# A change to a kernel

A Trainium2 kernel in raw Bass. Each change is traced through the code before it is run; then its result is given, and at the end why.

## The inputs

From the reference program:

~~~python
kernel_name = 'mk_seq_preln_d1_jaxref_r4_0e1c33'
~~~

The reference program's inputs, by name, type and shape:

~~~text
L0_attn_x: float32 [4, 2048, 256]
L0_attn_Wq: float32 [256, 256]
L0_attn_Wm: float32 [256, 256]
L0_attn_W1: float32 [256, 512]
L0_attn_W2: float32 [512, 256]
L0_attn_g1: float32 [256]
L0_attn_b1: float32 [256]
L0_attn_g2: float32 [256]
L0_attn_b2: float32 [256]
L0_ffn_sim_matrix: float32 [256, 8]
L0_ffn_gates: float32 [8]
L0_ffn_q_proj: float32 [8, 256, 128]
L0_ffn_k_proj: float32 [8, 256, 128]
L0_ffn_v_proj: float32 [8, 256, 128]
L0_ffn_o_proj: float32 [8, 128, 256]
~~~

## The kernel

This version passes the check below. Parts that the changes do not touch are left out, as marked.

~~~python
from contextlib import ExitStack
import concourse.bass as bass
from concourse import mybir
ALU = mybir.AluOpType
ACT = mybir.ActivationFunctionType
F32 = mybir.dt.float32
F32R = mybir.dt.float32r
AX_X = mybir.AxisListType.X
P = 128
TILES = 4
BLOCK = P * TILES
LN_EPS = 1e-5
ATTN_EPS = 1e-6
# ... lines 14 to 45 left out
    def __init__(self, sem, per, ahead=0):
        self.sem, self.per, self.ahead = sem, per, ahead
    def at(self, n, k=None):
        return value((n + self.ahead) * self.per + (self.per if k is None else k))
    def grant(self, eng):
        eng.sem_inc(self.sem, self.ahead * self.per)
def settle(eng, paces):
    eng.sem_inc(paces[eng.engine])
# ... lines 54 to 81 left out
def stage1(nc, t, d):
    B, NB, C = d["B"], d["NB"], d["C"]
    H = 8
    with ExitStack() as st:
# ... lines 86 to 168 left out
        paces = {e.engine: c.sem(f"pace_{k}") for k, e in enumerate((nc.sync, nc.gpsimd, nc.vector, nc.scalar))}
        with nc.Block() as block:
            @block.sync
            def _(sp):
# ... lines 173 to 185 left out
                def load_x(blk):
                    before = blk.plus(-2)
                    sp.wait_ge(h_ready.sem, h_ready.at(before.s))
                    settle(sp, paces)
                    sp.wait_ge(base_ready.sem, base_ready.at(before.s))
                    settle(sp, paces)
                    sp.dma_start(x[:, blk.par, :, :], rows(x2d, blk, C)).then_inc(x_in[blk.par].sem, 16)
                def store_base(blk):
                    sp.wait_ge(base_ready.sem, base_ready.at(blk.s))
                    settle(sp, paces)
                    sp.dma_start(rows(base2d, blk, C), base[:, blk.par, :, :]).then_inc(base_out[blk.par].sem, 16)
                def store_feat(blk):
                    sp.wait_ge(feat_ready.sem, feat_ready.at(blk.s))
                    settle(sp, paces)
# ... lines 200 to 227 left out
                settle(sp, paces)
            @block.gpsimd
            def _(pool):
# ... lines 231 to 235 left out
                pool.memset(t["minus_one"][:, :], -1.0).then_inc(consts, 1)
# ... lines 237 to 243 left out
                def row_scales(blk):
# ... lines 245 to 249 left out
                    settle(pool, paces)
                    pool.tensor_scalar(ve[:, p, :], mv[:, p, :, 1], LN_EPS, None, ALU.add).then_inc(pool_small.sem, 1)
                    pool.tensor_scalar(negmu[:, p, :], mv[:, p, :, 0], -1.0, None, ALU.mult).then_inc(pool_small.sem, 1)
                    pool.wait_ge(pool_small.sem, pool_small.at(blk.s, 1))
                    pool.tensor_tensor(rstd[:, p, :], ve[:, p, :], t["minus_half"][:, 0:TILES], ALU.pow).then_inc(pool_small.sem, 1)
                    pool.wait_ge(pool_small.sem, pool_small.at(blk.s, 3))
                    settle(pool, paces)
                    pool.tensor_scalar(rstd1[:, p, :], rstd[:, p, :], 1.0, None, ALU.add).then_inc(pool_small.sem, 1)
# ... lines 258 to 263 left out
                pool.tensor_tensor(simn[:, 1, :], simn[:, 0, :], t["half"][:, 0:8], ALU.pow).then_inc(gate_pool, 1)
# ... lines 265 to 267 left out
                pool.tensor_tensor(simn[:, 2, :], simn[:, 0, :], t["minus_one"][:, 0:8], ALU.pow).then_inc(gate_pool, 1)
                pool.wait_ge(gate_act, 1)
                pool.tensor_scalar(gates[:, 0, :], gates[:, 1, :], 1.0, None, ALU.add).then_inc(gate_pool, 1)
                pool.wait_ge(gate_pool, 4)
                pool.tensor_tensor(t["sig"][:, :], gates[:, 0, :], t["minus_one"][:, 0:8], ALU.pow).then_inc(gate_pool, 1)
                row_scales(first.plus(2))
                wqkv_raw, wo_raw = w_raw[:, 0:6 * d["E"] * d["D"]], w_raw[:, 6 * d["E"] * d["D"]:]
                def body(blk):
                    pool.wait_ge(feat_ready.sem, feat_ready.at(blk.s))
                    if blk.j == 0:
                        pool.wait_ge(ks_done.sem, ks_done.at(blk.b - 1))
                        settle(pool, paces)
                        pool.tensor_copy(fsum[:, :, :], feat[:, blk.par, :, :]).then_inc(summed.sem, 1)
                    else:
                        pool.wait_ge(summed.sem, summed.at(blk.s - 1))
                        pool.tensor_tensor(fsum[:, :, :], fsum[:, :, :], feat[:, blk.par, :, :], ALU.add).then_inc(summed.sem, 1)
# ... lines 284 to 286 left out
                    settle(pool, paces)
# ... lines 288 to 298 left out
            def _(dve):
# ... lines 300 to 304 left out
                def moments(blk):
# ... lines 306 to 310 left out
                    settle(dve, paces)
# ... lines 312 to 326 left out
                def features(blk):
# ... lines 328 to 331 left out
                    for bank in range(2):
                        dve.wait_ge(exp_ready.sem, exp_ready.at(blk.s, bank + 1))
                        dve.scalar_tensor_tensor(out=feat[:, blk.par, 2 * bank:2 * bank + 2, :],
                                                 in0=q[:, blk.par, 2 * bank:2 * bank + 2, :], scalar=0.0,
                                                 in1=expneg[:, bank, :, :], op0=ALU.max, op1=ALU.add).then_inc(feat_ready.sem, 1)
# ... lines 337 to 390 left out
            def _(act):
# ... lines 392 to 426 left out
                def body(blk):
# ... lines 428 to 442 left out
                    if blk.j == NB - 1:
# ... lines 444 to 447 left out
                        settle(act, paces)
                        act.wait_ge(fold_hi.sem, fold_hi.at(blk.b))
                        settle(act, paces)
                        act.wait_ge(fold_lo.sem, fold_lo.at(blk.b))
                        settle(act, paces)
# ... lines 453 to 460 left out
            def _(pe):
# ... lines 462 to 475 left out
                        pe.wait_ge(lo_ready.sem, lo_ready.at(blk.s, half + 1))
                    for i in range(TILES):
                        cols = slice(i * P, (i + 1) * P)
                        last = product(pe, qp[i // 2][:, i % 2, :],
                                       [((hT_hi[:, hf, cols], hT_lo[:, hf, cols]), (wq_hi[:, hf, :], wq_lo[:, hf, :]))
                                        for hf in range(2)])
                        if i % 2:
                            last.then_inc(q_done.sem, 1)
                first = Blk(0, 0, B, NB)
                pe.wait_ge(consts, 11)
                pe.wait_ge(wq_split, 3)
                for half in range(2):
                    last = pe.matmul(misc[0][:, 0:8], ones[:, :], simsq[:, half, :], start=(half == 0), stop=(half == 1))
                last.then_inc(gate_pe, 1)
                transposes(first)
                project_q(first)
                transposes(first.plus(1))
                project_q(first.plus(1))
                def values_keys(blk, tiles):
                    for i in tiles:
                        pe.wait_ge(feat_ready.sem, feat_ready.at(blk.s, i // 2 + 1))
                        for half in range(2):
                            last = pe.matmul(kvp[half][:, 0, :], q[:, blk.par, i, half * P:(half + 1) * P], feat[:, blk.par, i, :],
                                             start=(blk.j == 0 and i == 0), stop=(blk.j == NB - 1 and i == TILES - 1))
                    return last
                def fold(blk):
                    pe.wait_ge(summed.sem, summed.at(blk.s))
                    pe.wait_ge(fold_lo.sem, fold_lo.at(blk.b - 1))
                    for i in range(TILES):
                        last = pe.matmul(misc[0][:, 0:C], ones[:, :], fsum[:, i, :], start=(i == 0), stop=(i == TILES - 1))
                    last.then_inc(ks_done.sem, 1)
                    pe.wait_ge(kv_masked.sem, kv_masked.at(blk.b))
                    for half in range(2):
                        last = pe.matmul(misc[1][:, half * C:(half + 1) * C], kvT[:, half, :], wm[:, half, :], start=True, stop=True)
                    last.then_inc(g_done.sem, 1)
                    for nh in range(2):
                        for half in range(2):
                            last = pe.matmul(kvp[0][:, nh, half * P:(half + 1) * P], wm[:, half, nh * P:(nh + 1) * P],
                                             kvT[:, half, :], start=True, stop=True)
                    last.then_inc(gT_done.sem, 1)
                def fold_hidden(blk):
                    pe.wait_ge(gT_copied.sem, gT_copied.at(blk.b))
                    pe.wait_ge(ks_copied.sem, ks_copied.at(blk.b))
                    pe.wait_ge(fold_lo.sem, fold_lo.at(blk.b, 1))
                    for half in range(2):
                        for nh in range(2):
                            last = pe.matmul(misc[half][:, :], gT[:, nh, half * P:(half + 1) * P], w1[:, nh, :],
                                             start=(nh == 0), stop=(nh == 1))
                        last.then_inc(gw_done.sem, 1)
                def body(blk):
                    after = blk.plus(2)
                    values_keys(blk, (0, 1))
                    if after is not None:
                        transposes(after)
                    last = values_keys(blk, (2, 3))
                    last.then_inc(kv_read.sem, 1)
                    if blk.j == NB - 1:
                        fold(blk)
                    if after is not None:
                        project_q(after)
# ... lines 536 to 545 stand in the diff
    B, NB, C, E, D = d["B"], d["NB"], d["C"], d["E"], d["D"]
    W3 = 3 * D
    CH = TILES * E
    with ExitStack() as st:
        c = Ctx(nc, st, "b_")
        feat = c.sb("feat", [P, 2, TILES, C])
        base = c.sb("base", [P, 2, TILES, C])
        ksum = c.sb("ksum", [P, C])
        g_hi = c.sb("g_hi", [P, 2, C], F32R)
        g_lo = c.sb("g_lo", [P, 2, C], F32R)
        gw_hi = c.sb("gw_hi", [P, 2, 2 * C], F32R)
        gw_lo = c.sb("gw_lo", [P, 2, 2 * C], F32R)
        den = c.sb("den", [P, 2, TILES * 8])
        z = c.sb("z", [P, TILES * 8])
        fz = c.sb("fz", [P, TILES, C])
        fT_hi = c.sb("fT_hi", [P, 2, BLOCK], F32R)
        fT_lo = c.sb("fT_lo", [P, 2, BLOCK], F32R)
        hid_hi = c.sb("hid_hi", [P, 4, BLOCK], F32R)
        hid_lo = c.sb("hid_lo", [P, 4, BLOCK], F32R)
        g1b = c.sb("g1b", [P, C])
        g2b = c.sb("g2b", [P, C])
        b1b = c.sb("b1b", [P, C])
        b2b = c.sb("b2b", [P, C])
        b12 = c.sb("b12", [P, C])
        stats = c.sb("stats", [P, 3, TILES, 6])
        mv = c.sb("mv", [P, 3, TILES, 2])
        ve = c.sb("ve", [P, 3, TILES])
        rstd = c.sb("rstd", [P, 3, TILES])
        negmu = c.sb("negmu", [P, TILES])
        negmur = c.sb("negmur", [P, TILES])
        nrm = c.sb("nrm", [P, 4, TILES])
        rnorm = c.sb("rnorm", [P, TILES])
        u = c.sb("u", [P, TILES, C])
        x1 = c.sb("x1", [P, 2, TILES, C])
        h2 = c.sb("h2", [P, TILES, C])
        h2T_hi = c.sb("h2T_hi", [P, 2, 2, BLOCK], F32R)
        h2T_lo = c.sb("h2T_lo", [P, 2, 2, BLOCK], F32R)
        lg = c.sb("lg", [P, TILES, E])
        logit = c.sb("logit", [P, TILES, E])
        above = c.sb("above", [P, TILES, E, E])
        atleast = c.sb("atleast", [P, TILES, E, E])
        before = c.sb("before", [P, E, E])
        notbefore = c.sb("notbefore", [P, E, E])
        rank = c.sb("rank", [P, TILES, E])
        top = c.sb("top", [P, 3, TILES])
        fallback = c.sb("fallback", [P, TILES, E])
        positive = c.sb("positive", [P, TILES, E])
        mask = c.sb("mask", [P, 2, TILES, E])
        gated = c.sb("gated", [P, TILES, E])
        expo = c.sb("expo", [P, 2, TILES, E])
        halves = c.sb("halves", [P, TILES, 6])
        total = c.sb("total", [P, 2, TILES])
        route = c.sb("route", [P, 2, TILES, E])
        acc = c.sb("acc", [P, TILES, W3])
        v_hi = c.sb("v_hi", [P, 2, TILES, D], F32R)
        v_lo = c.sb("v_lo", [P, 2, TILES, D], F32R)
        qk_hi = c.sb("qk_hi", [P, 2, 2, BLOCK], F32R)
        qk_lo = c.sb("qk_lo", [P, 2, 2, BLOCK], F32R)
        F = [c.ps(f"F{i}", [P, BLOCK]) for i in range(4)]
        X = [c.ps(f"X{i}", [P, W3]) for i in range(4)]
# ... lines 606 to 610 left out
        fold_in = c.flag("fold_in", 16 * 4)
        prod_ready = c.flag("prod_ready", 1)
        den_ready = c.flag("den_ready", 1)
        z_steps = c.flag("z_steps", 2)
# ... lines 615 to 618 left out
        f_lo = c.flag("f_lo", 2)
# ... lines 620 to 662 left out
        paces = {e.engine: c.sem(f"pace_{k}") for k, e in enumerate((nc.sync, nc.gpsimd, nc.vector))}
        with nc.Block() as block:
            @block.sync
            def _(sp):
# ... lines 667 to 674 left out
                def load_fold(b):
                    r = bass.ds(value(b * P), P)
                    sp.dma_start(g_hi[:, :, :].bitcast(F32).rearrange("p h n -> p (h n)"), t["g_hi"][r, :]).then_inc(fold_in.sem, 16)
                    sp.dma_start(g_lo[:, :, :].bitcast(F32).rearrange("p h n -> p (h n)"), t["g_lo"][r, :]).then_inc(fold_in.sem, 16)
                    sp.dma_start(gw_hi[:, :, :].bitcast(F32).rearrange("p h n -> p (h n)"), t["gw_hi"][r, :]).then_inc(fold_in.sem, 16)
                    sp.dma_start(gw_lo[:, :, :].bitcast(F32).rearrange("p h n -> p (h n)"), t["gw_lo"][r, :]).then_inc(fold_in.sem, 16)
# ... lines 681 to 687 left out
                    sp.dma_start(dst[:, :], t[name].partition_broadcast(P)).then_inc(setup_in, 16)
                def body(blk):
                    nxt, after = blk.plus(1), blk.plus(2)
                    if after is not None:
                        sp.wait_ge(fz_ready.sem, fz_ready.at(blk.s))
                        settle(sp, paces)
                        load_feat(after)
                        sp.wait_ge(res_ready.sem, res_ready.at(blk.s))
                        settle(sp, paces)
                        load_base(after)
                    if blk.j == NB - 2 and after is not None:
                        sp.wait_ge(prod_ready.sem, prod_ready.at(nxt.s))
                        settle(sp, paces)
                        load_ksum(after.b)
                        sp.wait_ge(hid_done.sem, hid_done.at(nxt.s))
                        settle(sp, paces)
                        load_fold(after.b)
                    sp.wait_ge(v_lo_ready.sem, v_lo_ready.at(blk.s))
                    settle(sp, paces)
                    sp.dma_start(rows(t["v_hi"], blk, D), v_hi[:, blk.par, :, :].bitcast(F32)).then_inc(v_out[blk.par].sem, 16)
                    sp.dma_start(rows(t["v_lo"], blk, D), v_lo[:, blk.par, :, :].bitcast(F32)).then_inc(v_out[blk.par].sem, 16)
                    cols = bass.ds(value(blk.s * BLOCK), BLOCK)
                    for name, src, ready in (("T_hi", qk_hi, qk_hi_ready), ("T_lo", qk_lo, qk_lo_ready)):
                        sp.wait_ge(ready.sem, ready.at(blk.s))
                        settle(sp, paces)
                        for i, w in enumerate("qk"):
                            sp.dma_start(t[w + name][:, cols], src[:, blk.par, i, :].bitcast(F32)).then_inc(qk_out[blk.par].sem, 16)
                    if nxt is not None:
                        store_front(nxt)
                def store_front(blk):
                    sp.wait_ge(x1_steps.sem, x1_steps.at(blk.s))
                    settle(sp, paces)
                    sp.dma_start(rows(t["x1"], blk, C), x1[:, blk.par, :, :]).then_inc(x1_out[blk.par].sem, 16)
                    sp.wait_ge(route_ready.sem, route_ready.at(blk.s))
                    settle(sp, paces)
                    sp.dma_start(rows(t["route"], blk, E), route[:, blk.par, :, :]).then_inc(route_out[blk.par].sem, 16)
                store_front(first)
                loop_blocks(sp, B, NB, body)
                for par in range(2):
                    for g in (x1_out, route_out, v_out, qk_out):
                        sp.wait_ge(g[par].sem, g[par].at(turns - 1))
                        settle(sp, paces)
            @block.gpsimd
            def _(pool):
                v_lo_ready.grant(pool)
                route_ready.grant(pool)
                pool.memset(before[:, :, :], 1.0).then_inc(setup, 1)
                pool.wait_ge(setup, 1)
                pool.affine_select(out=before[:, :, :], in_=before[:, :, :], compare_op=ALU.is_gt, fill=0.0, base=0,
                                   pattern=[[1, E], [-1, E]], channel_multiplier=0).then_inc(setup, 1)
                pool.wait_ge(setup, 2)
                pool.tensor_scalar(notbefore[:, :, :], before[:, :, :], -1.0, 1.0, ALU.mult, ALU.add).then_inc(setup, 1)
                pool.wait_ge(setup_in, 64)
                pool.tensor_tensor(b12[:, :], b1b[:, :], b2b[:, :], ALU.add).then_inc(setup, 1)
                pool.wait_ge(setup, 4)
                def ksum_product(blk):
                    pool.wait_ge(feat_in[blk.par].sem, feat_in[blk.par].at(blk.turn))
                    pool.wait_ge(ks_in.sem, ks_in.at(blk.b))
                    if not (isinstance(blk.s, int) and blk.s == 0):
                        pool.wait_ge(f_transposed.sem, f_transposed.at(blk.s - 1))
# ... lines 748 to 759 stand in the diff
                def residual(blk):
                    pool.wait_ge(base_in[blk.par].sem, base_in[blk.par].at(blk.turn))
                    pool.wait_ge(x1_out[blk.par].sem, x1_out[blk.par].at(blk.turn - 1))
                    pool.tensor_tensor(x1[:, blk.par, :, :], base[:, blk.par, :, :],
                                       b12[:, :].unsqueeze(1).to_broadcast([P, TILES, C]), ALU.add).then_inc(res_ready.sem, 1)
                def rstds(blk, n):
                    pool.wait_ge(mv_ready.sem, mv_ready.at(blk.s, (n + 1) * TILES))
                    settle(pool, paces)
                    pool.tensor_scalar(ve[:, n, :], mv[:, n, :, 1], LN_EPS, None, ALU.add).then_inc(rstd_steps.sem, 1)
                    pool.wait_ge(rstd_steps.sem, rstd_steps.at(blk.s, 2 * n + 1))
                    pool.tensor_tensor(rstd[:, n, :], ve[:, n, :], t["minus_half"][:, 0:TILES], ALU.pow).then_inc(rstd_steps.sem, 1)
                def x1_scales(blk):
                    pool.wait_ge(rstd_steps.sem, rstd_steps.at(blk.s))
                    settle(pool, paces)
                    pool.tensor_scalar(negmu[:, :], mv[:, 2, :, 0], -1.0, None, ALU.mult).then_inc(h2_steps.sem, 1)
                    pool.wait_ge(h2_steps.sem, h2_steps.at(blk.s, 1))
                    pool.tensor_tensor(negmur[:, :], negmu[:, :], rstd[:, 2, :], ALU.mult).then_inc(h2_steps.sem, 1)
                    pool.tensor_scalar(nrm[:, 0, :], mv[:, 2, :, 1], float(C), None, ALU.mult).then_inc(rn_steps.sem, 1)
                    pool.wait_ge(rn_steps.sem, rn_steps.at(blk.s, 1))
                    pool.tensor_tensor(nrm[:, 1, :], nrm[:, 0, :], t["half"][:, 0:TILES], ALU.pow).then_inc(rn_steps.sem, 1)
                    pool.wait_ge(rn_steps.sem, rn_steps.at(blk.s, 2))
                    pool.tensor_tensor(nrm[:, 2, :], nrm[:, 1, :], rstd[:, 2, :], ALU.mult).then_inc(rn_steps.sem, 1)
                    pool.wait_ge(rn_steps.sem, rn_steps.at(blk.s, 3))
                    settle(pool, paces)
                    pool.tensor_scalar(nrm[:, 3, :], nrm[:, 2, :], NORM_EPS, None, ALU.max).then_inc(rn_steps.sem, 1)
                    pool.wait_ge(rn_steps.sem, rn_steps.at(blk.s, 4))
                    pool.tensor_tensor(rnorm[:, :], nrm[:, 3, :], t["minus_one"][:, 0:TILES], ALU.pow).then_inc(rn_steps.sem, 1)
                def routing(blk):
                    p = blk.par
                    pool.wait_ge(expo_ready.sem, expo_ready.at(blk.s))
                    pool.wait_ge(mask_ready.sem, mask_ready.at(blk.s))
                    pool.tensor_tensor(expo[:, 1, :, :], expo[:, 0, :, :], mask[:, p, :, :], ALU.mult).then_inc(route_steps.sem, 1)
                    pool.wait_ge(route_steps.sem, route_steps.at(blk.s, 1))
                    pool.tensor_tensor(halves[:, :, 0:4], expo[:, 1, :, 0:4], expo[:, 1, :, 4:8], ALU.add).then_inc(route_steps.sem, 1)
                    pool.wait_ge(route_steps.sem, route_steps.at(blk.s, 2))
                    pool.tensor_tensor(halves[:, :, 4:6], halves[:, :, 0:2], halves[:, :, 2:4], ALU.add).then_inc(route_steps.sem, 1)
                    pool.wait_ge(route_steps.sem, route_steps.at(blk.s, 3))
                    pool.tensor_tensor(total[:, 0, :], halves[:, :, 4], halves[:, :, 5], ALU.add).then_inc(route_steps.sem, 1)
                    pool.wait_ge(route_steps.sem, route_steps.at(blk.s, 4))
                    pool.tensor_tensor(total[:, 1, :], total[:, 0, :], t["minus_one"][:, 0:TILES], ALU.pow).then_inc(route_steps.sem, 1)
                    pool.wait_ge(route_steps.sem, route_steps.at(blk.s, 5))
                    pool.wait_ge(route_out[p].sem, route_out[p].at(blk.turn - 1))
                    pool.tensor_tensor(route[:, p, :, :], expo[:, 1, :, :],
                                       total[:, 1, :].unsqueeze(2).to_broadcast([P, TILES, E]), ALU.mult).then_inc(route_ready.sem, 1)
                def v_low(blk, i):
                    p = blk.par
                    if i == 0:
                        pool.wait_ge(v_out[p].sem, v_out[p].at(blk.turn - 1))
                    pool.wait_ge(v_hi_ready.sem, v_hi_ready.at(blk.s, i + 1))
                    pool.tensor_tensor(v_lo[:, p, i, :], acc[:, i, 2 * D:], v_hi[:, p, i, :].bitcast(F32),
                                       ALU.subtract).then_inc(v_lo_ready.sem, 1)
                ksum_product(first)
                normalise_feat(first)
                residual(first)
                ksum_product(first.plus(1))
                normalise_feat(first.plus(1))
                for n in range(3):
                    rstds(first, n)
                x1_scales(first)
# ... lines 819 to 843 left out
                    for half in range(2):
                        act.wait_ge(f_transposed.sem, f_transposed.at(blk.s, half + 1))
                        act.activation(fT_hi[:, half, :], F[half][:, :], ACT.Copy).then_inc(f_hi.sem, 1)
                def hidden_high(blk, k):
                    act.wait_ge(hid_done.sem, hid_done.at(blk.s, k + 1))
                    act.activation(hid_hi[:, k, :], F[k % 2][:, :], ACT.Relu).then_inc(h_hi.sem, 1)
                def normalise_x1(blk):
                    act.wait_ge(h2_steps.sem, h2_steps.at(blk.s))
                    act.wait_ge(x1_steps.sem, x1_steps.at(blk.s))
                    for i in range(TILES):
                        act.activation(h2[:, i, :], x1[:, blk.par, i, :], ACT.Identity, scale=rstd[:, 2, i:i + 1],
                                       bias=negmur[:, i:i + 1]).then_inc(h2_ready.sem, 1)
                def h2_high(blk):
                    for half in range(2):
                        act.wait_ge(h2_transposed.sem, h2_transposed.at(blk.s, half + 1))
                        act.activation(h2T_hi[:, blk.par, half, :], F[2 + half][:, :], ACT.Copy).then_inc(h2_hi.sem, 1)
                def gate_exp(blk):
                    act.wait_ge(expo_in.sem, expo_in.at(blk.s))
                    act.activation(expo[:, 0, :, :], gated[:, :, :], ACT.Exp).then_inc(expo_ready.sem, 1)
                def v_high(blk, i):
                    act.wait_ge(combined.sem, combined.at(blk.s, last_of_tile(i) + 1))
                    if i == 0:
                        act.wait_ge(v_out[blk.par].sem, v_out[blk.par].at(blk.turn - 1))
                    act.activation(v_hi[:, blk.par, i, :], acc[:, i, 2 * D:], ACT.Copy).then_inc(v_hi_ready.sem, 1)
                def qk_high(blk):
                    act.wait_ge(qk_out[blk.par].sem, qk_out[blk.par].at(blk.turn - 1))
                    act.wait_ge(qk_transposed.sem, qk_transposed.at(blk.s))
                    for k in range(2):
                        act.activation(qk_hi[:, blk.par, k, :], F[2 + k][:, :], ACT.Copy).then_inc(qk_hi_ready.sem, 1)
                f_high(first)
                for k in range(4):
                    hidden_high(first, k)
                normalise_x1(first)
                h2_high(first)
                f_high(first.plus(1))
                gate_exp(first)
                def body(blk):
                    nxt, after = blk.plus(1), blk.plus(2)
                    if nxt is not None:
                        for k in range(4):
                            hidden_high(nxt, k)
                        normalise_x1(nxt)
                    v_high(blk, 0)
                    v_high(blk, 1)
                    if nxt is not None:
                        h2_high(nxt)
                        gate_exp(nxt)
                    v_high(blk, 2)
                    v_high(blk, 3)
                    if after is not None:
                        f_high(after)
                    qk_high(blk)
                loop_blocks(act, B, NB, body)
            @block.vector
            def _(dve):
                combined.grant(dve)
                qk_lo_ready.grant(dve)
                msg = [F[2 + i // 2][:, (i % 2) * C:(i % 2 + 1) * C] for i in range(TILES)]
                mlp = [F[i // 2][:, (i % 2) * C:(i % 2 + 1) * C] for i in range(TILES)]
                def denominators(blk):
# ... lines 904 to 909 stand in the diff
                                      ALU.subtract).then_inc(f_lo.sem, 1)
                def moments(blk, n, i):
                    if n == 0:
                        dve.wait_ge(msg_done.sem, msg_done.at(blk.s, i // 2 + 1))
                    elif n == 1:
                        dve.wait_ge(mlp_done.sem, mlp_done.at(blk.s, i // 2 + 1))
                    else:
                        dve.wait_ge(x1_steps.sem, x1_steps.at(blk.s, TILES + i + 1))
                    src = (msg[i], mlp[i], x1[:, blk.par, i, :])[n]
                    dve.bn_stats(stats[:, n, i, :], src).then_inc(st_ready.sem, 1)
                def gather(blk, n):
                    dve.wait_ge(st_ready.sem, st_ready.at(blk.s, (n + 1) * TILES))
                    settle(dve, paces)
                    for i in range(TILES):
                        dve.bn_aggr(mv[:, n, i, :], stats[:, n, i, :]).then_inc(mv_ready.sem, 1)
                def centre(blk, n, i):
                    dve.wait_ge(mv_ready.sem, mv_ready.at(blk.s, n * TILES + i + 1))
                    dve.scalar_tensor_tensor(out=u[:, i, :], in0=(msg, mlp)[n][i], scalar=mv[:, n, i, 0:1],
                                             in1=(g1b, g2b)[n][:, :], op0=ALU.subtract, op1=ALU.mult).then_inc(u_ready.sem, 1)
                def add_norm(blk, n, i):
                    dve.wait_ge(u_ready.sem, u_ready.at(blk.s, n * TILES + i + 1))
                    dve.wait_ge(rstd_steps.sem, rstd_steps.at(blk.s, 2 * n + 2))
                    if n == 0:
                        dve.wait_ge(res_ready.sem, res_ready.at(blk.s))
                    else:
                        dve.wait_ge(x1_steps.sem, x1_steps.at(blk.s, i + 1))
                    dve.scalar_tensor_tensor(out=x1[:, blk.par, i, :], in0=u[:, i, :], scalar=rstd[:, n, i:i + 1],
                                             in1=x1[:, blk.par, i, :], op0=ALU.mult, op1=ALU.add).then_inc(x1_steps.sem, 1)
                def hidden_low(blk, k):
                    dve.wait_ge(h_hi.sem, h_hi.at(blk.s, k + 1))
                    dve.scalar_tensor_tensor(out=hid_lo[:, k, :], in0=F[k % 2][:, :], scalar=0.0,
                                             in1=hid_hi[:, k, :].bitcast(F32), op0=ALU.max, op1=ALU.subtract).then_inc(h_lo.sem, 1)
                def h2_low(blk, half):
                    dve.wait_ge(h2_hi.sem, h2_hi.at(blk.s, half + 1))
                    dve.tensor_tensor(h2T_lo[:, blk.par, half, :], F[2 + half][:, :], h2T_hi[:, blk.par, half, :].bitcast(F32),
                                      ALU.subtract).then_inc(h2_lo.sem, 1)
                def logits(blk):
                    dve.wait_ge(rn_steps.sem, rn_steps.at(blk.s))
                    for bank in range(2):
                        dve.wait_ge(lg_done.sem, lg_done.at(blk.s, bank + 1))
                        dve.tensor_tensor(lg[:, 2 * bank:2 * bank + 2, :],
                                          F[bank][:, :].rearrange("p (t n) -> p t n", t=2)[:, :, 0:E],
                                          rnorm[:, 2 * bank:2 * bank + 2].unsqueeze(2).to_broadcast([P, 2, E]),
                                          ALU.mult).then_inc(lg_ready.sem, 1)
                def router(blk, part):
                    p = blk.par
                    def per_tile(a):
                        return a.unsqueeze(2).to_broadcast([P, TILES, E])
                    def pairs(a):
                        return a.rearrange("p t e j -> p t (e j)")
                    def order(a):
                        return a[:, :, :].rearrange("p e j -> p (e j)").unsqueeze(1).to_broadcast([P, TILES, E * E])
                    def step(k, ins):
                        ins.then_inc(gate_steps.sem, 1)
                        dve.wait_ge(gate_steps.sem, gate_steps.at(blk.s, k))
                    lj = logit[:, :, :].unsqueeze(2).to_broadcast([P, TILES, E, E])
                    le = logit[:, :, :].unsqueeze(3).to_broadcast([P, TILES, E, E])
                    if part == 0:
                        dve.wait_ge(lg_ready.sem, lg_ready.at(blk.s))
                        step(1, dve.tensor_tensor(logit[:, :, :], lg[:, :, :],
# ... lines 970 to 977 left out
                    if part == 2:
                        dve.wait_ge(pair_steps.sem, pair_steps.at(blk.s, 4))
                        dve.tensor_tensor(pairs(above), pairs(above), pairs(atleast), ALU.add).then_inc(pair_steps.sem, 1)
# ... lines 981 to 984 left out
                        dve.tensor_reduce(rank[:, :, :], above[:, :, :, :], AX_X, ALU.add).then_inc(gate_steps.sem, 1)
# ... lines 986 to 995 left out
                def combine(blk, k):
# ... lines 997 to 1005 left out
                    else:
                        dve.wait_ge(combined.sem, combined.at(blk.s, k - 1))
                        dve.scalar_tensor_tensor(out=acc[:, i, :], in0=X[k % 4][:, :], scalar=m, in1=acc[:, i, :],
                                                 op0=ALU.mult, op1=ALU.add).then_inc(combined.sem, 1)
# ... lines 1010 to 1014 left out
                def front(blk, k):
                    for bank in at(DVE_AT, "msg_moments", k):
# ... lines 1017 to 1019 left out
                            gather(blk, 0)
                    for n in at(DVE_AT, "hidden_low", k):
                        hidden_low(blk, n)
                    for i in at(DVE_AT, "msg_centre", k):
                        centre(blk, 0, i)
                    for i in at(DVE_AT, "msg_add", k):
                        add_norm(blk, 0, i)
                    for i in at(DVE_AT, "mlp_moments", k):
                        moments(blk, 1, i)
                        if i == TILES - 1:
                            gather(blk, 1)
                    for i in at(DVE_AT, "mlp_centre", k):
                        centre(blk, 1, i)
                    for i in at(DVE_AT, "mlp_add", k):
                        add_norm(blk, 1, i)
                    for i in at(DVE_AT, "x1_moments", k):
                        moments(blk, 2, i)
                        if i == TILES - 1:
                            gather(blk, 2)
                    for half in at(DVE_AT, "h2_low", k):
                        h2_low(blk, half)
                    if at(DVE_AT, "logits", k):
                        logits(blk)
                    for part in at(DVE_AT, "router", k):
                        router(blk, part)
                dve.wait_ge(setup, 4)
                denominators(first)
                f_low(first, 0)
                f_low(first, 1)
                denominators(first.plus(1))
                for k in range(CH):
                    front(first, k)
                f_low(first.plus(1), 0)
                f_low(first.plus(1), 1)
                def body(blk):
                    nxt, after = blk.plus(1), blk.plus(2)
                    for k in range(CH):
                        if nxt is not None:
                            front(nxt, k)
                        if at(DVE_AT, "denominators", k) and after is not None:
                            denominators(after)
                        combine(blk, k)
                    if after is not None:
                        f_low(after, 0)
                        f_low(after, 1)
                    dve.wait_ge(qk_out[blk.par].sem, qk_out[blk.par].at(blk.turn - 1))
                    qk_low(blk)
                loop_blocks(dve, B, NB, body)
            @block.tensor
            def _(pe):
                qk_transposed.grant(pe)
                ident = t["ident"]
                def split(hi, lo, *at):
                    return hi[(slice(None), *at)], lo[(slice(None), *at)]
                def f_transpose(blk):
                    if not (isinstance(blk.s, int) and blk.s == 0):
                        pe.wait_ge(lg_ready.sem, lg_ready.at(blk.s - 1))
                    pe.wait_ge(fz_ready.sem, fz_ready.at(blk.s))
                    for half in range(2):
                        for i in range(TILES):
                            last = pe.transpose(F[half][:, i * P:(i + 1) * P], fz[:, i, half * P:(half + 1) * P], ident[:, :])
                        last.then_inc(f_transposed.sem, 1)
                def message(blk, bank):
                    pe.wait_ge(f_lo.sem, f_lo.at(blk.s))
                    pe.wait_ge(fold_in.sem, fold_in.at(blk.b))
                    for i in (2 * bank, 2 * bank + 1):
                        cols = slice(i * P, (i + 1) * P)
                        last = product(pe, F[2 + i // 2][:, (i % 2) * C:(i % 2 + 1) * C],
                                       [(split(fT_hi, fT_lo, hf, cols), split(g_hi, g_lo, hf)) for hf in range(2)])
                    last.then_inc(msg_done.sem, 1)
                def hidden(blk, k):
                    if k >= 2:
                        pe.wait_ge(h_lo.sem, h_lo.at(blk.s, k - 1))
                    cols = slice(k * P, (k + 1) * P)
                    product(pe, F[k % 2][:, :], [(split(gw_hi, gw_lo, hf, cols), split(fT_hi, fT_lo, hf)) for hf in range(2)])\
                        .then_inc(hid_done.sem, 1)
                def mlp(blk, i):
                    pe.wait_ge(h_lo.sem, h_lo.at(blk.s))
                    cols = slice(i * P, (i + 1) * P)
                    last = product(pe, F[i // 2][:, (i % 2) * C:(i % 2 + 1) * C],
                                   [(split(hid_hi, hid_lo, k, cols), split(t["w2_hi"], t["w2_lo"], k)) for k in range(4)])
                    if i % 2:
                        last.then_inc(mlp_done.sem, 1)
                def h2_transpose(blk):
                    for half in range(2):
                        for i in range(TILES):
                            pe.wait_ge(h2_ready.sem, h2_ready.at(blk.s, i + 1))
                            last = pe.transpose(F[2 + half][:, i * P:(i + 1) * P], h2[:, i, half * P:(half + 1) * P], ident[:, :])
                        last.then_inc(h2_transposed.sem, 1)
                def gate(blk, bank):
                    pe.wait_ge(h2_lo.sem, h2_lo.at(blk.s))
                    for i in (2 * bank, 2 * bank + 1):
                        cols = slice(i * P, (i + 1) * P)
                        last = product(pe, F[i // 2][:, (i % 2) * C:(i % 2 + 1) * C],
                                       [(split(h2T_hi, h2T_lo, blk.par, hf, cols), split(t["sn_hi"], t["sn_lo"], hf)) for hf in range(2)])
                    last.then_inc(lg_done.sem, 1)
                def expert(blk, k):
                    i, e = tile_expert(k)
                    pe.wait_ge(combined.sem, combined.at(blk.s, k - 3))
                    cols = slice(i * P, (i + 1) * P)
                    pairs = []
                    for hf in range(2):
                        w = slice((hf * E + e) * W3, (hf * E + e + 1) * W3)
                        pairs.append((split(h2T_hi, h2T_lo, blk.par, hf, cols), (t["wqkv_hi"][:, w], t["wqkv_lo"][:, w])))
                    product(pe, X[k % 4][:, :], pairs).then_inc(expert_done.sem, 1)
                def qk_transpose(blk):
                    for i in range(TILES):
                        pe.wait_ge(combined.sem, combined.at(blk.s, last_of_tile(i) + 1))
                        for k in range(2):
                            last = pe.transpose(F[2 + k][:, i * P:(i + 1) * P], acc[:, i, k * D:(k + 1) * D], ident[:, :])
                    last.then_inc(qk_transposed.sem, 1)
                def front(blk, k):
                    for bank in at(PE_AT, "message", k):
                        if bank == 0:
                            pe.wait_ge(qk_lo_ready.sem, qk_lo_ready.at(blk.s - 2))
                        message(blk, bank)
                    for n in at(PE_AT, "hidden", k):
                        hidden(blk, n)
                    for i in at(PE_AT, "mlp", k):
                        mlp(blk, i)
                    if at(PE_AT, "h2_transpose", k):
                        h2_transpose(blk)
                    for bank in at(PE_AT, "gate", k):
                        gate(blk, bank)
                f_transpose(first)
                for k in range(CH):
                    front(first, k)
                f_transpose(first.plus(1))
                def body(blk):
                    nxt, after = blk.plus(1), blk.plus(2)
                    for k in range(CH):
                        if nxt is not None:
                            front(nxt, k)
                        expert(blk, k)
# ... lines 1154 to 1158 left out
    def __init__(self, sem, counts, ahead=0):
        self.sem, self.counts, self.ahead = sem, counts, ahead
    def at(self, blk, k=None):
        within = sum(self.counts[:blk.j]) + (self.counts[blk.j] if k is None else k)
        return value((blk.b + self.ahead) * sum(self.counts) + within)
    def grant(self, eng):
        eng.sem_inc(self.sem, self.ahead * sum(self.counts))
def stage3(nc, t, d):
# ... lines 1167 to 1192 left out
        for at, e in enumerate(own):
# ... lines 1194 to 1213 left out
        for at, e in enumerate(order):
# ... lines 1215 to 1221 left out
    with ExitStack() as st:
# ... lines 1223 to 1244 left out
        S = [c.ps(f"S{i}", [P, BLOCK]) for i in range(4)]
# ... lines 1246 to 1279 left out
        paces = {e.engine: c.sem(f"pace_{k}") for k, e in enumerate((nc.sync, nc.gpsimd, nc.vector))}
        with nc.Block() as block:
            @block.sync
            def _(sp):
# ... lines 1284 to 1297 left out
                def load_x1(blk):
                    sp.wait_ge(stored[blk.par].sem, stored[blk.par].at(blk.turn - 1))
                    settle(sp, paces)
# ... lines 1301 to 1309 left out
                def body(blk):
# ... lines 1311 to 1313 left out
                    if more:
                        sp.wait_ge(s_done.sem, s_done.at(blk))
                        settle(sp, paces)
                        load_k(blk.b + 1, ch)
                    if after is not None:
                        sp.wait_ge(s_done.sem, s_done.at(blk))
                        settle(sp, paces)
# ... lines 1321 to 1323 left out
                    if more:
                        sp.wait_ge(pv_done.sem, pv_done.at(blk))
                        settle(sp, paces)
                        load_v(blk.b + 1, ch)
                    sp.wait_ge(summed.sem, summed.at(blk.s))
                    settle(sp, paces)
                    sp.wait_ge(added.sem, added.at(blk.s))
                    settle(sp, paces)
                    sp.dma_start(rows(t["out2d"], place(blk), C), x1[:, blk.par, :, :]).then_inc(stored[blk.par].sem, 16)
                loop_blocks(sp, B, NB, body)
                for g in stored:
                    sp.wait_ge(g.sem, g.at(B * NB // 2 - 1))
                    settle(sp, paces)
            @block.gpsimd
            def _(pool):
# ... lines 1339 to 1343 left out
                def body(blk):
                    p = blk.par
                    pool.wait_ge(rsum_ready.sem, rsum_ready.at(blk.s))
                    pool.tensor_tensor(rsum[:, 1, :], rsum[:, 0, :], t["minus_one"][:, 0:TILES], ALU.pow).then_inc(rinv_ready.sem, 1)
# ... lines 1348 to 1352 left out
                    for q in range(OUTS):
# ... lines 1354 to 1356 left out
                        pool.tensor_tensor(x1[:, p, i, :], x1[:, p, i, :], term[:, q % 4, :], ALU.add).then_inc(added.sem, 1)
# ... lines 1358 to 1402 left out
            def _(dve):
                p_lo.grant(dve)
                summed.grant(dve)
                def scores(blk, k):
# ... lines 1407 to 1410 left out
                    if ch == n - 1:
                        dve.tensor_tensor(S[k % 4][:, i * P:(i + 1) * P], S[k % 4][:, i * P:(i + 1) * P], causal[:, :],
                                          ALU.add).then_inc(causal_done.sem, 1)
# ... lines 1414 to 1422 left out
                def row_sums(blk):
                    dve.wait_ge(exp_done.sem, exp_done.at(blk))
                    dve.tensor_reduce(rsum[:, 0, :], csum[:, blk.par, :, 0:chunks(blk)], AX_X, ALU.add).then_inc(rsum_ready.sem, 1)
                def project(blk, r):
# ... lines 1427 to 1431 left out
                    for e in range(2):
                        dve.wait_ge(summed.sem, summed.at(blk.s, r + e))
                        dve.scalar_tensor_tensor(out=acc, in0=OUT_BANKS[r % 4][:, e * C:(e + 1) * C],
                                                 scalar=weight[:, blk.par, i, 2 * g + e:2 * g + e + 1],
                                                 in1=acc, op0=ALU.mult, op1=ALU.add).then_inc(summed.sem, 1)
# ... lines 1437 to 1521 left out
def dims():
    return dict(B=4, NB=4, C=256, E=8, D=128, WCOLS=2 * 8 * 384 + 8 * 256)
def build(nc, A, out, upto=3):
# ... lines 1525 to 1528 left out
    with ExitStack() as st:
        c = Ctx(nc, st, "")
        t = dict(x2d=A["x"].rearrange("b l c -> (b l) c"), out2d=out.rearrange("b l c -> (b l) c"), **A)
# ... lines 1532 to 1543 left out
        t["minus_one"] = c.sb("minus_one", [P, 32])
# ... lines 1545 to 1577 left out
~~~

## The check

Each version is built for the chip and then run in the instruction-level simulator with its race detector on. The run must end, and the outputs must be finite and agree with the reference within bounds. A version can fail by a data race, a semaphore race, a deadlock, NaN or inf, wrong values, a read of memory that it has not written, or a refusal by the build. The simulator fills memory that was never written with NaN and refuses most reads of bytes that still belong to an earlier tile.

## Change 1, to the kernel above

~~~diff
--- before.py
+++ after.py
@@ -536,10 +536,10 @@
                     if blk.j == NB - 1:
                         fold_hidden(blk)
                 loop_blocks(pe, B, NB, body)
-PE_AT = dict(message=(3, 4), hidden=(5, 6, 7, 8), mlp=(9, 10, 11, 12), h2_transpose=(22,), gate=(25, 26))
-DVE_AT = dict(msg_moments=(4, 5), hidden_low=(6, 7, 8, 9), msg_centre=(6, 6, 7, 7), msg_add=(9, 10, 11, 12), denominators=(10,),
-              mlp_moments=(11, 11, 13, 13), mlp_centre=(14, 14, 15, 15), mlp_add=(16, 16, 17, 17),
-              x1_moments=(17, 17, 18, 18), h2_low=(23, 24), logits=(27,), router=(28, 29, 30, 31))
+PE_AT = dict(message=(3, 4), hidden=(1, 2, 4, 5), mlp=(7, 8, 9, 10), h2_transpose=(21,), gate=(25, 26))
+DVE_AT = dict(msg_moments=(4, 5), hidden_low=(3, 4, 5, 6), msg_centre=(6, 6, 7, 7), msg_add=(8, 8, 9, 9), denominators=(8,),
+              mlp_moments=(9, 9, 11, 11), mlp_centre=(12, 12, 13, 13), mlp_add=(14, 14, 15, 15),
+              x1_moments=(15, 15, 16, 16), h2_low=(23, 24), logits=(27,), router=(28, 29, 30, 31))
 def at(slots, what, k):
     return [n for n, slot in enumerate(slots[what]) if slot == k]
 def stage2(nc, t, d):
@@ -748,12 +748,7 @@
                     pool.tensor_tensor(fz[:, :, :], feat[:, blk.par, :, :],
                                        ksum[:, :].unsqueeze(1).to_broadcast([P, TILES, C]), ALU.mult).then_inc(prod_ready.sem, 1)
                 def normalise_feat(blk):
-                    pool.wait_ge(den_ready.sem, den_ready.at(blk.s))
-                    settle(pool, paces)
-                    pool.tensor_scalar(den[:, 1, :], den[:, 0, :], ATTN_EPS, None, ALU.add).then_inc(z_steps.sem, 1)
-                    pool.wait_ge(z_steps.sem, z_steps.at(blk.s, 1))
-                    pool.tensor_tensor(z[:, :], den[:, 1, :], t["minus_one"][:, :], ALU.pow).then_inc(z_steps.sem, 1)
-                    pool.wait_ge(z_steps.sem, z_steps.at(blk.s, 2))
+                    pool.wait_ge(z_steps.sem, z_steps.at(blk.s))
                     pool.tensor_tensor(fz[:, :, :].rearrange("p t (h k) -> p (t h) k", h=8),
                                        feat[:, blk.par, :, :].rearrange("p t (h k) -> p (t h) k", h=8),
                                        z[:, :].unsqueeze(2).to_broadcast([P, TILES * 8, C // 8]), ALU.mult).then_inc(fz_ready.sem, 1)
@@ -904,6 +899,11 @@
                     dve.wait_ge(prod_ready.sem, prod_ready.at(blk.s))
                     dve.tensor_reduce(den[:, 0, :], fz[:, :, :].rearrange("p t (h k) -> p (t h) k", h=8),
                                       AX_X, ALU.add).then_inc(den_ready.sem, 1)
+                    dve.wait_ge(den_ready.sem, den_ready.at(blk.s))
+                    dve.tensor_scalar(den[:, 1, :], den[:, 0, :], ATTN_EPS, None, ALU.add).then_inc(z_steps.sem, 1)
+                    dve.wait_ge(z_steps.sem, z_steps.at(blk.s, 1))
+                    settle(dve, paces)
+                    dve.reciprocal(z[:, :], den[:, 1, :]).then_inc(z_steps.sem, 1)
                 def f_low(blk, half):
                     dve.wait_ge(f_hi.sem, f_hi.at(blk.s, half + 1))
                     dve.tensor_tensor(fT_lo[:, half, :], F[half][:, :], fT_hi[:, half, :].bitcast(F32),
~~~

### Trace

1. The diff, hunk by hunk.
 - `PE_AT`: `hidden` moves from slots 5-8 to 1, 2, 4, 5; `mlp` from 9-12 to 7-10; `h2_transpose` from 22 to 21. `message` stays at 3, 4. PSUM banks involved: F[0] to F[3].
 - `DVE_AT`: `hidden_low` moves to 3-6, `msg_add` to 8, 8, 9, 9, `denominators` to 8. The `mlp_*` and `x1_moments` slots move earlier by two.
 - `normalise_feat`: the pool add and pow on `den`/`z` are gone; it now waits for `z_steps.at(blk.s)`.
 - `denominators`: DVE waits on its own `den_ready`, writes `den[:, 1, :]`, waits `z_steps` 1, settles, and writes `z` with `reciprocal`. Semaphores: `den_ready`, `z_steps`.

2. The z move, counts. `z_steps = c.flag("z_steps", 2)`. For block 0 the add brings it to 1, DVE waits for 1, and the reciprocal brings it to 2, which pool awaits. For block s the values are 2s+1 and 2s+2. Both increments belong to DVE and none to pool, so the total still fits the flag. `den_ready` keeps one increment per block, and DVE waits for s+1 before reading `den[:, 0, :]`. The Trainium skill says a same-engine read-after-write on VectorE is not safe by DRAIN alone; both dependent reads here have a semaphore wait. The operands are fp32 in SBUF, legal for VectorE.

3. The z move, overwriting. Can DVE overwrite `z` while pool still reads it for the previous block? DVE first waits for `prod_ready.at(blk.s)`. Pool's `ksum_product` for that block waits for `f_transposed.at(blk.s - 1)`. PE posts that only after `pe.wait_ge(fz_ready.sem, fz_ready.at(blk.s))` for the previous block, and `fz_ready` is the increment of the instruction that reads `z`. Closed by that chain, which also covers the previous read of `den[:, 1, :]`, since pool waited for the reciprocal's increment before that multiply.

4. PE order in the prologue after the change. `f_transpose(first)` waits for `fz_ready`, then transposes into F[0] and F[1], adding to `f_transposed` after each half. Then `front(first, k)`:
 - k=0: nothing.
 - k=1: `hidden(first, 0)`.
 - k=2: `hidden(first, 1)`.
 - k=3: wait on `qk_lo_ready`, then `message(first, 0)`.
 - k=4: `message(first, 1)`, then `hidden(first, 2)`.
 - k=5: `hidden(first, 3)`.
 Before the change the first hidden product stood at k=5, after both messages.

5. What orders `hidden(first, 0)` after its inputs? Its only wait is `if k >= 2: pe.wait_ge(h_lo.sem, h_lo.at(blk.s, k - 1))`, so k=0 and k=1 wait for nothing. Its product reads `gw_hi, gw_lo` and `fT_hi, fT_lo`. The waits for those stand only in `message`: `pe.wait_ge(f_lo.sem, f_lo.at(blk.s))` and `pe.wait_ge(fold_in.sem, fold_in.at(blk.b))`. They used to cover hidden because message came first in PE program order. At k=1 neither has been executed. `product(pe, ...)` receives no semaphore or block argument, so it has no handle from which to derive `f_lo.at(blk.s)`.

6. The reads. `fT_hi` is written by ACT in `f_high`, after `act.wait_ge(f_transposed.sem, f_transposed.at(blk.s, half + 1))`. `fT_lo` is written by DVE in `f_low`, after `f_hi`. The last preceding PE data wait is `fz_ready`, which comes before the transposes and hence before both writers. So PE reads `fT_hi` and `fT_lo` with no ordering against their first writes. In time PE follows its transposes at once, so the bytes would probably not yet be there. The `gw_hi`/`gw_lo` DMAs also lack the `fold_in` completion wait on this path.

7. The write. `product(pe, F[k % 2][:, :], ...)` for k=0 writes F[0] across all of BLOCK = 512 fp32 columns, the whole bank. ACT reads `F[half][:, :]` in `f_high`, and DVE reads the same bank in `f_low(first, 0)`. Neither is awaited by PE. The product can destroy the transposed features, and it can touch the bank while ACT or DVE reads it. The Trainium skill's PSUM page says a TensorE write and another engine's read of one bank and quadrant at the same time raise a collision, which the hardware does not arbitrate. F[1] has the same exposure at k=2.

8. Does a later trip get cover from elsewhere? In `body(blk)` with s=0, PE reaches `front(nxt, 1)` after `f_transpose(first.plus(1))` and `expert(blk, 0)`. That expert waits for `combined.at(0, -3)`, which is not past any combine of block 0. DVE executes `f_low(first.plus(1), ...)` just before its own body, so those early combined values do not show it. `f_transpose` waits for `lg_ready.at(blk.s - 1)`, the old readers of F[0] and F[1], not the new f readers. In a middle trip, s=7, `hidden` for block 8 follows `expert(blk, 0)`, whose wait again reaches only into block 6's last combines. DVE's `f_low` for block 8 follows combine 31 of block 6. The gap remains. In the last trip nxt is None and no hidden is issued, but the preceding trips already contain the gap.

9. Could the new order stop in a cycle? PE k=4, `hidden(2)`, needs `h_lo` 1, from DVE slot 3. PE k=5 needs `h_lo` 2, from DVE slot 4. PE k=7, `mlp(0)`, needs all four, with the last at DVE slot 6. DVE slot 6 also needs `combine(5)`, which PE's `expert(5)` feeds. In the body ACT begins with four `hidden_high` calls, fed by `hid_done`, so it does not need v work first. `mlp_moments` 0 at DVE 9 needs the PE slot 8 product; 2 and 3 at DVE 11 need PE slot 10. No cycle appears in these printed lines. The full pool body order is left out.

10. `denominators` against the rest. At slot 8, `front` issues `msg_add` 0 and 1 first, then `denominators(after)`. It needs pool's product for `after`, which needs `f_transposed` for nxt, posted before this body. Formerly `msg_add` 0 at slot 9 also preceded `denominators` at 10, so pool must already supply `rstds(nxt, 0)` before it depends on the denominators. Closed.

11. Fold reload. SP overwrites `g_hi` after `hid_done.at(nxt.s)`, the fourth hidden product. `message` bank 1 at k=4 still precedes `hidden(3)` at k=5, and the skill states that MATMULs complete in program order. Closed. `h2_transpose` at 21 waits for `h2_ready`, which follows `x1_steps`, hence the last msg readers of F[2] and F[3]. Closed.

12. Weighing. The certain fault on every schedule is the missing ordering from step 5. In the first block `hidden(first, 0)` reads `fT_hi`/`fT_lo` and overwrites F[0] with nothing ordering it against ACT's and DVE's accesses. An unwritten read is a consequence of the same gap and could be the form in which it surfaces. With the race detector on, unordered accesses to SBUF and PSUM are the expected first report. The z move itself holds. The forecast is a data race.

Verdict before the run: it fails with a data race (chance of passing: 3 in 100).

### Result

The version failed with a data race.

~~~text
PsumBankConflict: PSUM bank conflict (core 0): Activation READ(b_F0) and the earlier PE WRITE(b_F0) both use PSUM bank 0, partitions 0-31, and nothing orders them: the earlier instruction is PE instruction #707 and engine Activation is only synchronized with PE instructions through #702.
Prior Instruction I-6697 :  PE Matmult out=[dt.float32@b_F0_set:[[512, 128], [1, 512]]] in=[dt.float32r@b_fT_lo_set:[[1024, 128], [1, 512]], dt.float32r@b_gw_hi_set:[[1024, 128], [1, 128]]] start_tensor_calc=True stop_tensor_calc=False tile_size=(128, 128) tile_position=(0, 0) 
Current Instruction I-3339 : ACT Activation wait:S[b_f_transposed]>=1 out=[dt.float32r@b_fT_hi_set:[[1024, 128], [1, 512]]] in=[dt.float32@b_F0_set:[[512, 128], [1, 512]], 0, 1, 0] func=ActivationFunctionType.Copy  update:S[b_f_hi]++1
~~~

## Trying a fix

Steps 5 and 7 found this. PE instruction #707 is the Matmult of `hidden(first, 0)` into b_F0; ACT's Copy in `f_high` waits only for b_f_transposed>=1, which covers PE through #702. Hidden product 0 must itself wait for `f_lo` and `fold_in`; PE order then covers the others.

~~~diff
--- before.py
+++ after.py
@@ -1089,4 +1089,7 @@
                     last.then_inc(msg_done.sem, 1)
                 def hidden(blk, k):
+                    if k == 0:
+                        pe.wait_ge(f_lo.sem, f_lo.at(blk.s))
+                        pe.wait_ge(fold_in.sem, fold_in.at(blk.b))
                     if k >= 2:
                         pe.wait_ge(h_lo.sem, h_lo.at(blk.s, k - 1))
~~~

A full `f_lo` count follows both ACT copies and both DVE subtractions, so F[0], F[1], `fT_hi` and `fT_lo` are safe; `fold_in` covers `gw_hi` and `gw_lo`. DVE issues `f_low` before the front that needs it, and SP reloads the fold after `hid_done` of the previous block, so no cycle appears. No count changes. The remaining risk is a second fault in the moved slots, chiefly against the left-out pool body. Chance of passing: 87 in 100.

The patched version passed the check.

The run confirms that the two waits at hidden product 0 close the fault with every new slot kept; the patched version was not run on a chip. The `f_lo` order added is only what that product's inputs and bank need. The same two waits in `message` are now redundant, since slot 1 precedes slot 3 on PE. No run tested the `fold_in` wait alone, so its need rests on the code.

## Why change 1 failed

The deciding rule is that two engines' uses of one PSUM bank and quadrant must be ordered. It comes from the message and from the Trainium skill's PSUM page, which reports a collision and wrong reads. Before the change, the two waits at the head of `message` protected the hidden products, through PE program order alone. The code alone also lets PE overwrite transposes still needed. A chip could be harmed too (not run).

The trace in hindsight. The forecast was right. Steps 5 and 7 decided it, and both hold. Step 6's "would probably not yet be there" was put as likely, and the message bears it out for the simulator, since it names PE's write of F[0] as earlier than the ACT read that writes `fT_hi`. Step 9 leaves the pool body order open, and step 10 leans on that order too; the patched version keeps the same slots and passes, which settles both for the simulator. Step 6's second gap, `gw_hi`/`gw_lo` read without `fold_in`, is closed in the patched version by the added wait, though no run showed it separately. The z move of steps 2 and 3 also stays in the patched version.

To carry over. When a slot table moves one PE step ahead of another, list the waits that stand only inside the overtaken step, and check which buffers and PSUM banks of the moved step they had protected through program order.
